# A change to a kernel

A Trainium2 kernel in raw Bass. Each change is traced through the code before it is run; then its result is given, and at the end why.

## The inputs

From the reference program:

~~~python
kernel_name = 'mk_gnn_ffn_d2_gnn_r8_db3a78'
~~~

The reference program's inputs, by name, type and shape:

~~~text
x: float32 [1250, 512]
src: int32 [20000]
dst: int32 [20000]
edge_attr_2: float32 [20000, 2]
L0_gnn_Wl: float32 [3, 512, 512]
L0_gnn_bl: float32 [3, 512]
L0_gnn_Wr: float32 [3, 512, 512]
L0_gnn_br: float32 [3, 512]
L0_gnn_We: float32 [3, 2, 512]
L0_gnn_att: float32 [3, 512]
L0_gnn_b_out: float32 [3, 512]
L0_gnn_gamma: float32 [3, 512]
L0_gnn_beta: float32 [3, 512]
L0_ffn_router_w: float32 [8, 512]
L0_ffn_w_gate: float32 [8, 512, 1024]
L0_ffn_w_up: float32 [8, 512, 1024]
L0_ffn_w_down: float32 [8, 1024, 512]
L1_gnn_W1: float32 [512, 1024]
L1_gnn_a_src1: float32 [4, 256]
L1_gnn_a_dst1: float32 [4, 256]
L1_gnn_b1: float32 [1024]
L1_gnn_W2: float32 [1024, 1024]
L1_gnn_a_src2: float32 [4, 256]
L1_gnn_a_dst2: float32 [4, 256]
L1_gnn_b2: float32 [1024]
L1_gnn_Wfc: float32 [1024, 512]
L1_gnn_bfc: float32 [512]
L1_ffn_Wr: float32 [512, 8]
L1_ffn_br: float32 [8]
L1_ffn_W1: float32 [8, 512, 256]
L1_ffn_b1: float32 [8, 256]
L1_ffn_W2: float32 [8, 256, 512]
L1_ffn_b2: float32 [8, 512]
~~~

## The kernel

This version passes the check below. Parts that the changes do not touch are left out, as marked.

~~~python
import numpy as np
import concourse.bass as bass
from concourse import mybir
from concourse.alu_op_type import AluOpType as ALU
from contextlib import ExitStack, contextmanager
F32, BF16, I32, U32 = mybir.dt.float32, mybir.dt.bfloat16, mybir.dt.int32, mybir.dt.uint32
ACT = mybir.ActivationFunctionType
AX = mybir.AxisListType
P = 128
N, E, D = 1250, 20000, 512
NT = -(-N // P)
LAST = N - (NT - 1) * P
KC = D // P
EP, EK = 125, 160
SUP = 2 * P
NSUP = (E + NT * (SUP - 1)) // SUP
TILES = 2 * NSUP
COLS = TILES + NT
UN = 8
STEPS = TILES // UN
GT = 16
GROUPS = TILES // GT
HALVES = 2 * STEPS
XW = D + 4
H, C = 4, 256
HC = H * C
HW = H * (C + 1)
# ... lines 28 to 31 left out
PICKS = 2 * NT
CHUNKS = [(0, 512), (512, 512), (1024, NT * P - 1024)]
BIG = 2.0 ** 100
SLOPE = 0.2
EPS = 1e-5
ADDS = NT + TILES * 3 // 4
assert TILES % UN == 0 and KC == 4
AT_ADP, AT_MAX0, AT_MAX1 = 7 * 512, 6 * 512, 7 * 512
IDENT, IOTA, TRI, ONES = 0, P, 2 * P, 3 * P
SUPI, GI, XI, BSEL, QSEL = 4 * P, 4 * P + NSUP, 4 * P + NSUP + NT, 4 * P + NSUP + NT + 8, 4 * P + NSUP + NT + 11
TOK = QSEL + 4
CFW = TOK + NT
SEL = 4 * P
SEL0 = SEL + UN * H
CBW = SEL0 + GT
# ... lines 47 to 73 left out
    def __init__(self, engine, sem):
        self.engine, self.sem, self.n, self.loop_at, self.per = engine, sem, 0, None, 0
    def step(self, instruction):
        instruction.then_inc(self.sem, 1)
        self.n += 1
    def settle(self):
        at = self.n if self.loop_at is None else self.loop_at * self.per + self.n
        self.engine.wait_ge(self.sem, at)
    def all_but(self, last):
        self.engine.wait_ge(self.sem, self.n - last)
    @contextmanager
    def loop(self, i, count, per):
        first = self.n
        self.loop_at, self.per = i, per
        yield
        assert self.n == first + per, (self.n - first, per)
        self.loop_at, self.n = None, first + count * per
def build(nc, a, out, stop=99):
    ctx = ExitStack()
    with ctx:
        def sb(name, shape, dtype=F32):
            return ctx.enter_context(nc.sbuf_tensor(name, shape, dtype))
        def sem(name):
            return ctx.enter_context(nc.semaphore(name))
        def dram(name, shape, dtype=F32):
            return nc.dram_tensor(name, shape, dtype).ap()
# ... lines 100 to 106 left out
        X = sb("X", [P, NT, D])
        RA = sb("RA", [P, NT * (XW + D)])
        RT = sb("RT", [P, 10 * 1280])
        RW = sb("RW", [P, 8192])
        RO = sb("RO", [P, TILES * P], BF16)
        RB = sb("RB", [P, 4 * 512])
# ... lines 113 to 124 left out
        PS = ctx.enter_context(nc.psum_tensor("PS", [P, 8 * 512], F32))
        def bank(b, w=512, k=1):
            return PS[:, b * 512:b * 512 + w]
# ... lines 128 to 131 left out
        hx4 = RA[:, 0:NT * HW].rearrange("p (n h c) -> p n h c", h=H, c=C + 1)
# ... lines 133 to 137 left out
        ident, iota, tri, ones = (cf[:, o:o + P] for o in (IDENT, IOTA, TRI, ONES))
# ... lines 139 to 141 left out
        def carve(region, n):
            v = region[:, at[0]:at[0] + n]
            at[0] += n
            return v
        GE = NT * EK
# ... lines 147 to 196 left out
        wring1 = RW[:, 1536:1536 + UN * H * P].rearrange("p (t h d) -> p t h d", t=UN, h=H)
# ... lines 198 to 232 left out
        dw = RB[:, 384:384 + 208]
# ... lines 234 to 264 left out
        s_tab = sem("s_tab")
# ... lines 266 to 275 left out
        s_slotA = sem("s_slotA")
        s_apass = sem("s_apass")
        s_nidx = sem("s_nidx")
        s_z = sem("s_z")
        s_zd = sem("s_zd")
        s_st = sem("s_st")
        s_L = sem("s_L")
        s_mx = sem("s_mx")
        s_mr = sem("s_mr")
        s_m3 = sem("s_m3")
        s_md = sem("s_md")
        s_we = sem("s_we")
        s_ex = sem("s_ex")
        s_ai = sem("s_ai")
        s_wb = sem("s_wb")
        s_wa = sem("s_wa")
        s_pb = sem("s_pb")
        s_ac = sem("s_ac")
        s_ad3 = sem("s_ad3")
        s_adp = sem("s_adp")
        s_h2 = sem("s_h2")
        s_lp = sem("s_lp")
        s_lt = sem("s_lt")
        s_ltc = sem("s_ltc")
        s_fc = sem("s_fc")
        s_fcd = sem("s_fcd")
# ... lines 302 to 327 left out
        s_ct = sem("s_ct")
        s_ctc = sem("s_ctc")
# ... lines 330 to 334 left out
        def finish(sp):
            sp.wait_ge(s_out, 1)
            sp.dma_start(out[0:(NT - 1) * P, :].rearrange("(n p) d -> p n d", p=P), X[:, 0:NT - 1, :]).then_inc(s_out, 16)
            sp.dma_start(out[(NT - 1) * P:N, :], X[0:LAST, NT - 1, :]).then_inc(s_out, 16)
            sp.wait_ge(s_out, 33)
        @block.sync
        def _(sp):
# ... lines 342 to 351 left out
            def store_rows(table, rows, before):
                for n in (0, NT // 2):
                    sp.wait_ge(s_rows, before + n + NT // 2)
                    sp.dma_start(table[n * P:(n + NT // 2) * P].rearrange("(n p) d -> p n d", p=P),
                                 rows[:, n:n + NT // 2, :]).then_inc(s_tab, 16)
            for k in range(3):
                if k:
                    sp.wait_ge(s_ac, 2 * HALVES * k + 2)
                sp.dma_start(Wl, a["L0_gnn_Wl"][k].rearrange("(c p) d -> p c d", p=P)).then_inc(s_w, 16)
                sp.dma_start(Wr, a["L0_gnn_Wr"][k].rearrange("(c p) d -> p c d", p=P)).then_inc(s_w, 16)
# ... lines 362 to 372 left out
                if k == 0:
                    sp.wait_ge(s_esp, 1)
                    sp.wait_ge(s_bt, HALVES + 2)
                sp.wait_ge(s_ev, NT * (k + 1))
                for to, c in ((we0, 0), (we1, 1)):
# ... lines 378 to 393 left out
            def load_gate_up(t, u):
                e = sp.value_load(eidx[0:1, bass.ds(t, 1)], min_val=0, max_val=E0 - 1)
                sp.dma_start(wg[u], a["L0_ffn_w_gate"][bass.ds(e, 1)].rearrange("e (c p) d -> p (e c) d", p=P)).then_inc(s_wgu[u], 16)
                sp.dma_start(wu[u], a["L0_ffn_w_up"][bass.ds(e, 1)].rearrange("e (c p) d -> p (e c) d", p=P)).then_inc(s_wgu[u], 16)
                return e
            def load_down(e, u):
                sp.dma_start(wd[u], a["L0_ffn_w_down"][bass.ds(e, 1)].rearrange("e (c p) d -> p (e c) d", p=P)).then_inc(s_wdn[u], 16)
            def super_tile0(t, u, more):
                if more:
                    sp.wait_ge(s_gu, t * HB0 + HB0)
                    e = load_gate_up(t + 2, u)
                    sp.wait_ge(s_y, t * 2 + 4)
                    load_down(e, u)
                sp.wait_ge(s_ya, t * 2 + 4)
                sp.dma_start(y_d[bass.ds(t * SUP, SUP), :].rearrange("(j p) d -> p j d", p=P), yst).then_inc(s_yst, 16)
# ... lines 409 to 421 left out
            for k in range(2):
# ... lines 423 to 426 left out
                else:
                    sp.wait_ge(s_ac, 2 * HALVES * 4 + 2)
                    sp.dma_start(W2, a["L1_gnn_W2"].rearrange("(c p) d -> p c d", p=P)).then_inc(s_w, 16)
                sp.wait_ge(s_h, NT * 5)
# ... lines 431 to 437 left out
                store_rows(hx_d[k], hx, NT * (3 + k))
            sp.wait_ge(s_ac, 2 * HALVES * 5 + 2)
            sp.dma_start(Wfc, a["L1_gnn_Wfc"].rearrange("(c p) d -> p c d", p=P)).then_inc(s_w, 16)
            if stop <= 5:
# ... lines 442 to 447 left out
            def experts1(i, again):
                for u in range(2):
                    if again:
                        sp.wait_ge(s_yy, i * (2 * NT) + u * NT)
                    sp.dma_start(we1v[u], a["L1_ffn_W1"][bass.ds(i * 2 + u, 1)].rearrange("e (c p) d -> p (e c) d", p=P)).then_inc(s_we1[u], 16)
                    sp.dma_start(we2v[u], a["L1_ffn_W2"][bass.ds(i * 2 + u, 1)].rearrange("e (c p) d -> p (e c) d", p=P)).then_inc(s_we1[u], 16)
# ... lines 454 to 458 left out
        def _(pool):
# ... lines 460 to 478 left out
            pool.sem_inc(s_pb, 4)
            def gathers(nth, sums, table, ring):
                count = (STEPS + 1) * (2 * nth + sums) + SUPS0 * (nth > 2)
                def indices(step, u):
                    src = slots[:, bass.ds(step * UN, UN), 0:1].bitcast(I32)
                    pool.tensor_copy(idxr[:, UN * u:UN * u + UN], src.rearrange("p t c -> p (t c)")).then_inc(s_idx, 1)
# ... lines 485 to 487 left out
                with pool.Fori(0, STEPS // 2) as i:
                    for u in range(2):
                        pool.wait_ge(s_idx, i * 2 + count + u + 1)
                        for q in range(4):
                            pool.wait_ge(s_pb if sums else s_slotA, i * 8 + NSUP * nth + 4 * u + q + 1)
                            pool.sem_inc(s_pass, 1)
                            if q == 3:
# ... lines 495 to 500 left out
            for k in range(3):
                pool.wait_ge(s_bias, 64 * (k + 1))
                for n in range(NT):
                    pool.wait_ge(s_tpc, NT * k + n + 1)
                    pool.tensor_tensor(hin[:, n, :], hin[:, n, :], bout, ALU.add).then_inc(s_bo, 1)
                pool.wait_ge(s_tab, 32 * (k + 1))
                pool.wait_ge(s_proj, NT * (k + 1))
                pool.wait_ge(s_slots, 16)
# ... lines 509 to 521 left out
            def tokens_of(t, u):
                pool.wait_ge(s_xt, t + 1)
                pool.sem_inc(s_pass, 1)
                pool.tensor_copy(idxr[:, 2 * u:2 * u + 2], tokens[:, bass.ds(t * 2, 2)]).then_inc(s_idx, 1)
                pool.wait_ge(s_idx, t + 6 * (STEPS + 1) + 1)
                pool.sem_inc(s_pass, 1)
                for j in (2 * u, 2 * u + 1):
                    pool.indirect_dma_start(xg[:, j, :], None, h_d,
                                            bass.IndirectOffsetOnAxis(ap=idxr[:, j:j + 1], axis=0)).then_inc(s_xg[u], 16)
# ... lines 531 to 539 left out
            if stop <= 4:
                return
            for k in range(2):
                pool.wait_ge(s_als, 16 * (k + 1))
                pool.wait_ge(s_proj, NT * (4 + k))
                gathers(3 + k, 0, als_d[k], asr[:, :, :])
                pool.wait_ge(s_slotA, NSUP * (4 + k) + 4)
                pool.wait_ge(s_tab, 32 * (4 + k))
                gathers(3 + k, 1, hx_d[k], ring1)
        @block.scalar
        def _(act):
            def root(k):
                act.wait_ge(s_var, k + 1)
                act.activation(std[:, :], mv[:, :, 1], ACT.Sqrt).then_inc(s_std, 1)
            def keep_transposed(g0, parts):
                for g in range(g0, g0 + parts * NT):
                    n, c = (g - g0) // parts, 4 * ((g - g0) % parts)
                    act.wait_ge(s_tp, g + 1)
                    act.copy(xT[:, c:c + 4, n * P:n * P + P],
                             bank(6 + g % 2).rearrange("p (c t) -> p c t", c=4)).then_inc(s_tpc, 1)
            def weights(nth, w, scaled):
                act.wait_ge(s_we, (STEPS + 1) * nth + 1)
                act.activation(w[:, TILES:COLS, :], w[:, TILES:COLS, :], ACT.Exp).then_inc(s_ex, 1)
                with act.Fori(0, STEPS) as i:
                    act.wait_ge(s_we, i + (STEPS + 1) * nth + 2)
                    act.activation(w[:, bass.ds(i * UN, UN), :], w[:, bass.ds(i * UN, UN), :], ACT.Exp).then_inc(s_ex, 1)
                    if scaled:
                        act.wait_ge(s_ex, i + (STEPS + 1) * nth + 2)
                        for h in range(2):
                            act.wait_ge(s_wb, i * 2 + HALVES * nth + h + 1)
                            act.sem_inc(s_apass, 1)
                            for u in range(4 * h, 4 * h + 4):
                                for hd in (H - 2, H - 1):
                                    last = act.activation(wring1[:, u, hd, :], wring1[:, u, H - 1, :], ACT.Copy,
                                                          scale=w[:, bass.ds(i * UN + u, 1), hd:hd + 1].rearrange("p t c -> p (t c)"))
                            last.then_inc(s_wa, 1)
            root(0)
            for k in range(3):
                keep_transposed(NT * k, 1)
                if k == 0:
                    with act.Fori(0, STEPS) as i:
                        for h in range(2):
                            act.wait_ge(s_bt, i * 2 + h + 3)
                            act.sem_inc(s_apass, 1)
                            tb = bank(h, 320).bitcast(BF16)
                            act.copy(Oht[:, bass.ds((i * 2 + h) * 512, 512)], tb[:, 0:512])
                            act.copy(eaT[:, bass.ds((i * 2 + h) * P, P)], tb[:, 512:640])
                            act.copy(RT[:, bass.ds((i * 2 + h) * 64, 64)], bank(2 + h, 64)).then_inc(s_btc, 1)
                    act.wait_ge(s_est, 1)
                    act.copy(eaTs, bank(2, 192).bitcast(BF16)).then_inc(s_esc, 1)
                with act.Fori(0, GROUPS) as g:
                    act.wait_ge(s_lt, g + GROUPS * k + 1)
                    act.copy(lpT0[0:3 * GT, :], bank(6, P)[0:3 * GT, :]).then_inc(s_ltc, 1)
                weights(k, Wt.unsqueeze(2), False)
                root(k + 1)
            if stop <= 3:
                return
            root(4)
            keep_transposed(3 * NT, 1)
            act.wait_ge(s_re, 1)
            act.activation(sm[:, 30:40], sm[:, 20:30], ACT.Exp).then_inc(s_rx, 1)
            def keep_tokens(t, u):
                act.wait_ge(s_xt, t + 3)
                for j in range(2):
                    act.copy(xgT[:, u, :, j * P:j * P + P], bank(6 + j).rearrange("p (c t) -> p c t", c=KC)).then_inc(s_xc, 1)
            def gates(t):
                for b in range(HB0):
                    act.wait_ge(s_gu, t * HB0 + b + 1)
                    act.wait_ge(s_ht, t * HB0 + b + 1)
                    act.activation(sg[:, b % 2, :], bank(2 * (b % 2), SUP), ACT.Silu).then_inc(s_sg, 1)
# ... lines 610 to 619 left out
            for k in range(2):
                for n in range(NT):
                    act.wait_ge(s_proj, NT * (3 + k) + n + 1)
                    act.copy(hx4[:, n, :, 0:C], PS[:, 1024 * (n % 2):1024 * (n % 2) + HC].rearrange("p (h c) -> p h c", h=H)).then_inc(s_h2, 1)
                with act.Fori(0, STEPS) as i:
                    act.wait_ge(s_lt, i + STEPS * k + 3 * GROUPS + 1)
# ... lines 626 to 635 left out
        def _(pe):
            mmul = nc.tensor.matmul
            def hin_block(n, c):
                return hin[:, n, c * P:c * P + P]
            def hx_block(n, c):
                return hx4[:, n, c // 2, c % 2 * P:c % 2 * P + P]
            def transposed(g0, parts, q, src):
                for g in range(g0, g0 + parts * NT):
                    n, c = (g - g0) // parts, 4 * ((g - g0) % parts)
                    pe.wait_ge(s_h, NT * q + n + 1)
                    if g >= 2:
                        pe.wait_ge(s_tpc, g - 1)
                    for j in range(4):
                        last = nc.tensor.transpose(bank(6 + g % 2)[:, j * P:j * P + P],
                                                   src(n, c + j), ident)
                    last.then_inc(s_tp, 1)
            def at_edges(i, parts, heads, to, done):
                w = 3 * heads
                for u in range(UN):
                    last = mmul(PS[:, to + u * w:to + u * w + w], Oht[:, bass.ds((i * UN + u) * P, P)],
                                parts[:, bass.ds((i * 4 + u // 2) * w, w)], start=True, stop=True)
                last.then_inc(done, 1)
            def maxima_at(i, nth, parts, heads, to):
                pe.wait_ge(s_we, i + (STEPS + 1) * nth + 1)
                at_edges(i, parts, heads, to, s_md)
            def mask(b, i, h):
                mmul(b, bigid, Oht[:, bass.ds((i * 2 + h) * 512, 512)], start=True, stop=False)
                mmul(b, negbig, onesb.unsqueeze(1).to_broadcast([P, 4, P]), start=False, stop=False)
            def masked_heads(k):
                rows = 3 * UN * H
                def transpose_parts(i, more):
                    pe.wait_ge(s_lp, i + STEPS * k + 4)
                    nc.tensor.transpose(bank(6, 64).bitcast(BF16)[0:rows, :], lp[:, 0:rows], identb).then_inc(s_lt, 1)
                    if more:
                        at_edges(i + 1, parts1, H, AT_ADP, s_adp)
                def heads_of(i):
                    for h in range(2):
                        for hd in range(H):
                            m = h * H + hd
                            pe.wait_ge(s_mr, i * (2 * H) + HALVES * (3 + H * k) + m - 1)
                            b = bank(m % 4)
                            mask(b, i, h)
                            if m == 0:
                                pe.wait_ge(s_ltc, i + STEPS * k + 3 * GROUPS + 1)
                            for j in range(4):
                                c = SEL + (4 * h + j) * H + hd
                                last = mmul(b[:, j * P:j * P + P], cb[0:rows, c:c + 1].to_broadcast([rows, P]), lpT[0:rows, :],
                                            start=False, stop=(j == 3))
                            last.then_inc(s_mx, 1)
                at_edges(0, parts1, H, AT_ADP, s_adp)
                transpose_parts(0, True)
                with pe.Fori(0, STEPS - 2) as i:
                    heads_of(i)
                    transpose_parts(i + 1, True)
                heads_of(STEPS - 2)
                transpose_parts(STEPS - 1, False)
                heads_of(STEPS - 1)
            def masked(k):
                rows = 3 * GT
                def transpose_group(g):
                    mmul(bank(6, P)[0:rows, :], lp0[:, bass.ds(g * rows, rows)], identb, start=True, stop=True).then_inc(s_lt, 1)
                def group(g):
                    for m in range(GT // 4):
                        pe.wait_ge(s_mr, g * (GT // 4) + HALVES * k + m + 1)
                        b = bank(4 + m % 2)
                        mask(b, g * 2 + m // 2, m % 2)
                        if m == 0:
                            pe.wait_ge(s_ltc, g + GROUPS * k + 1)
                        for j in range(4):
                            c = SEL0 + 4 * m + j
                            last = mmul(b[:, j * P:j * P + P], cb[0:rows, c:c + 1].to_broadcast([rows, P]), lpT0[0:rows, :],
                                        start=False, stop=(j == 3))
                        last.then_inc(s_mx, 1)
                pe.wait_ge(s_lp, k + 1)
                transpose_group(0)
                with pe.Fori(0, GROUPS - 1) as g:
                    group(g)
                    transpose_group(g + 1)
                group(GROUPS - 1)
            pe.wait_ge(s_const, 32)
            pe.wait_ge(s_tot, 1)
            mmul(bank(0, NT), tri[0:EP, 0:P], sm[0:EP, 0:NT], start=True, stop=True)
            mmul(bank(1, NT), ones[0:EP, :], sm[0:EP, 0:NT], start=True, stop=True).then_inc(s_pref, 1)
            pe.wait_ge(s_route, 1)
            pe.wait_ge(s_nidx, 1)
            pe.sem_inc(s_mr, 2)
            pe.sem_inc(s_ac, 2)
            for k in range(3):
                transposed(NT * k, 1, k, hin_block)
                pe.wait_ge(s_w, 32 * (k + 1))
                for n in range(NT):
                    pe.wait_ge(s_tpc, NT * k + n + 1)
                    if n >= 2:
                        pe.wait_ge(s_ev, NT * k + n - 1)
                    for side, w in enumerate((Wl, Wr)):
                        for c in range(KC):
                            last = mmul(bank(2 * (n % 2) + side), xT[:, c, n * P:n * P + P], w[:, c, :],
                                        start=(c == 0), stop=(c == KC - 1))
                    last.then_inc(s_proj, 1)
                if k == 0:
                    pe.wait_ge(s_ev, NT)
                    pe.sem_inc(s_btc, 2)
                    pe.sem_inc(s_bt, 2)
                    with pe.Fori(0, STEPS) as i:
                        for h in range(2):
                            pe.wait_ge(s_oh, i * 2 + h + 1)
# ... lines 742 to 751 left out
                            last.then_inc(s_bt, 1)
                    pe.wait_ge(s_btc, HALVES + 2)
                    pe.wait_ge(s_esp, 1)
                    for j in range(3):
# ... lines 756 to 793 left out
                def sums(i, more):
                    if more:
                        maxima_at(i + 1, k, parts0, 1, AT_MAX0)
                    for h in range(2):
                        pe.wait_ge(s_wb, i * 2 + HALVES * k + h + 1)
                        for q in range(2):
                            pe.wait_ge(s_g[2 * h + q], i * 32 + 32 * (STEPS * (2 * k + 1) + 1))
                            pe.wait_ge(s_ac, i * 4 + 2 * HALVES * k + 2 * h + q + 1)
                            for j in range(2):
                                u = 4 * h + 2 * q + j
# ... lines 804 to 813 left out
            def router(q):
                for n in range(NT):
                    pe.wait_ge(s_tpc, q + n + 1)
                    for c in range(KC):
                        last = mmul(bank(4)[:, 8 * n:8 * n + 8], xT[:, c, n * P:n * P + P], rw[:, c, :],
                                    start=(c == 0), stop=(c == KC - 1))
                last.then_inc(s_rt, 1)
# ... lines 821 to 830 left out
            def transpose_tokens(t, u, fill):
                pe.wait_ge(s_xg[u], fill * 32)
                for j in range(2):
                    for c in range(KC):
                        last = nc.tensor.transpose(bank(6 + j)[:, c * P:c * P + P], xg[:, 2 * u + j, c * P:c * P + P], ident)
                last.then_inc(s_xt, 1)
# ... lines 837 to 864 left out
            for k in range(2):
# ... lines 866 to 881 left out
                def head_sums(i, more):
                    for h in range(2):
                        pe.wait_ge(s_wa, i * 2 + HALVES * k + h + 1)
                        for q in range(2):
                            pe.wait_ge(s_g[2 * h + q], i * 32 + 32 * (STEPS * (7 + 2 * k) + 1))
                            pe.wait_ge(s_ac, i * 4 + 2 * HALVES * (3 + k) + 2 * h + q + 1)
                            ahead = more and h == 0 and q == 1
                            if ahead:
                                maxima_at(i + 1, 3 + k, parts1, H, AT_MAX1)
                            for hd in range(H):
                                if ahead and hd == H - 1:
                                    pe.wait_ge(s_we, i + (STEPS + 1) * (3 + k) + 3)
                                for j in range(2):
                                    u = 4 * h + 2 * q + j
                                    last = mmul(bank(4 * q + hd, C + 1), wring1[:, u, hd, :],
                                                ring1[:, u, (C + 1) * hd:(C + 1) * hd + C + 1], start=(j == 0), stop=(j == 1))
                            last.then_inc(s_pb, 1)
                with pe.Fori(0, STEPS - 1) as i:
                    head_sums(i, True)
                head_sums(STEPS - 1, False)
# ... lines 902 to 905 left out
                if n >= 2:
                    pe.wait_ge(s_fcd, n - 1)
                for c in range(8):
                    last = mmul(bank(n % 2), xT[:, c, n * P:n * P + P], Wfc[:, c, :], start=(c == 0), stop=(c == 7))
                last.then_inc(s_fc, 1)
            if stop <= 5:
                return
            transposed(9 * NT, 1, 7, hin_block)
            pe.wait_ge(s_rwl, 16 * 5)
            router(9 * NT)
            pe.wait_ge(s_dw, 2)
            for n in range(NT):
                if n >= 2:
                    pe.wait_ge(s_ctc, n - 1)
                nc.tensor.transpose(bank(6 + n % 2)[:, 0:P], dw[:, 8 * n:8 * n + P], ident).then_inc(s_ct, 1)
                pe.wait_ge(s_ctc, n + 1)
                if n >= 2:
                    pe.wait_ge(s_cbd, n - 1)
                mmul(bank(4 + n % 2), cwT[:, n % 2, :], b2p, start=True, stop=True).then_inc(s_cb, 1)
            pe.wait_ge(s_cbd, NT)
            pe.sem_inc(s_hd, 2)
            pe.sem_inc(s_yd, 2)
            pe.sem_inc(s_yy, NT)
            with pe.Fori(0, E1 // 2) as i:
                for u in range(2):
                    pe.wait_ge(s_we1[u], i * 32 + 32)
                    for b in range(6):
# ... lines 933 to 946 left out
        def _(dve):
            v = nc.vector
            S = Steps(dve, s_dve)
            do, settle = S.step, S.settle
            def norm_stats(src):
                for n in range(NT):
                    do(v.bn_stats(st[:, n, :], src[:, n, :]))
                settle()
                for n in range(NT):
                    do(v.bn_aggr(mv[:, n, :], st[:, n, :]))
                settle()
                v.tensor_scalar(mv[:, :, 1], mv[:, :, 1], EPS, None, ALU.add).then_inc(s_var, 1)
            def root_back(k):
                dve.wait_ge(s_std, k + 1)
                do(v.reciprocal(rstd[:, :], std[:, :]))
                settle()
            def layer_norm(k):
                norm_stats(X)
                root_back(k)
                for n in range(NT):
                    v.tensor_scalar(hin[:, n, :], X[:, n, :], mv[:, n, 0:1], rstd[:, n:n + 1],
                                    ALU.subtract, ALU.mult).then_inc(s_h, 1)
            def split(dst3, src, rest):
                do(v.tensor_copy(dst3[0], src))
                settle()
                do(v.tensor_tensor(rest, src, dst3[0], ALU.subtract))
                settle()
                do(v.tensor_copy(dst3[1], rest))
                settle()
                do(v.tensor_tensor(dst3[2], rest, dst3[1], ALU.subtract))
                settle()
# ... lines 978 to 1047 left out
            def ring_logits(k):
# ... lines 1049 to 1057 left out
                with dve.Fori(0, STEPS) as i:
                    for h in range(2):
                        done = i * UN + COLS * k + NT + 4 * h
                        added = i * 6 + ADDS * k + NT + 3 * h
                        def add(j, used):
                            dve.wait_ge(s_z, done + j + 1)
                            dve.wait_ge(s_st, used)
                            v.tensor_tensor(zr[:, (h + j) % 2, :], bank(j), ring0[:, 4 * h + j, 0:D], ALU.add).then_inc(s_zd, 1)
                        def logit(j, z):
                            v.scalar_tensor_tensor(zr[:, (h + j) % 2, :] if j < 3 else junk, z, 0.0, att, ALU.max, ALU.mult,
                                                   accum_out=Rt[:, bass.ds(i * UN + 4 * h + j, 1)]).then_inc(s_st, 1)
                        def rows_used(pair):
                            u = 4 * h + 2 * pair
                            v.tensor_copy(Lal[:, bass.ds(i * UN + u, 2)], ring0[:, u:u + 2, D]).then_inc(s_slotA, 1)
# ... lines 1072 to 1085 left out
                        rows_used(1)
            def maxima(i, at, heads, first, banks):
                for h in range(2):
                    for hd in range(heads):
                        kk = h * heads + hd
                        dve.wait_ge(s_mx, i * (2 * heads) + at + kk + 3)
                        v.tensor_reduce(Mx[:, hd, bass.ds(i * 4 + 2 * h, 2)],
                                        bank(first + kk % banks).rearrange("p (s t) -> p s t", s=2), AX.X, ALU.max).then_inc(s_mr, 1)
            def to_supers(tmp, values, parts, whole, heads, done):
                w = whole.rearrange("p (s h) -> p s h", h=heads)
                for hd in range(heads):
                    do(v.tensor_tensor(tmp, values[:, :, hd:hd + 1].to_broadcast([P, NT, NSUP]), gneg[:, :, :], ALU.add))
                    settle()
                    do(v.tensor_reduce(w[:, :, hd], tmp.rearrange("p n s -> p s n"), AX.X, ALU.max))
                    settle()
                of = parts.rearrange("p (s h b) -> p s h b", h=heads, b=3)
                split([of[:, :, :, b] for b in range(3)], w, w)
                v.tensor_copy(sm[:, 0:1], sm[:, 1:2]).then_inc(done, 1)
            def at_edge(to, heads):
                return PS[:, to:to + UN * 3 * heads].rearrange("p (t h b) -> p t h b", h=heads, b=3)
            def exponents(i, nth, to, logits, w):
                at = bass.ds(i * UN, UN)
                dve.wait_ge(s_md, i + STEPS * nth + 1)
                do(v.tensor_reduce(w[:, at, :], at_edge(to, w.shape[2]), AX.X, ALU.add))
                settle()
                do(v.tensor_tensor(w[:, at, :], logits[:, at, :], w[:, at, :], ALU.subtract))
                settle()
                v.tensor_scalar(w[:, at, :], w[:, at, :], 0.0, None, ALU.min).then_inc(s_we, 1)
            def node_maxima(tmp, parts, whole, own, heads):
                for hd in range(heads):
                    do(v.tensor_tensor(tmp, Mx[:, hd, :].unsqueeze(1).to_broadcast([P, NT, NSUP]), gneg[:, :, :], ALU.add))
                    settle()
                    do(v.tensor_reduce(mm[:, :, hd], tmp, AX.X, ALU.max))
                    settle()
                do(v.tensor_tensor(mm[:, :, 0:heads], mm[:, :, 0:heads], own, ALU.max))
                settle()
                to_supers(tmp, mm, parts, whole, heads, s_m3)
            for k in range(3):
# ... lines 1124 to 1136 left out
                if k == 0:
# ... lines 1138 to 1144 left out
                    with dve.Fori(0, STEPS) as i:
                        for h in range(2):
# ... lines 1147 to 1149 left out
                            v.tensor_copy(ohr[:, h, 4, :], epf.bitcast(BF16)[:, bass.ds((i * 2 + h) * P, P)]).then_inc(s_oh, 1)
                    dve.wait_ge(s_btc, HALVES + 2)
                    for c in range(2):
                        whole = easum[:, :, 9 * c]
# ... lines 1154 to 1190 left out
                dve.wait_ge(s_st, COLS * (k + 1))
                dve.wait_ge(s_slotA, NSUP * (k + 1) + 4)
                do(v.scalar_tensor_tensor(Rt, Rt, 1.0 - SLOPE, Lal[:, :], ALU.mult, ALU.add))
                settle()
                do(v.scalar_tensor_tensor(Rt, slots[:, :, 2], sm[:, 92:93], Rt, ALU.mult, ALU.add))
                settle()
                v.scalar_tensor_tensor(Rt, slots[:, :, 3], sm[:, 93:94], Rt, ALU.mult, ALU.add).then_inc(s_L, 1)
                dve.wait_ge(s_L, k + 1)
                group = lambda r: r.rearrange("p (g j) -> p g j", j=GT)
                of = lp0.rearrange("p (g b j) -> p g b j", b=3, j=GT)
                split([of[:, :, b, :] for b in range(3)], group(Rt[:, 0:TILES]), group(lrest0))
                v.tensor_copy(sm[:, 0:1], sm[:, 1:2]).then_inc(s_lp, 1)
                with dve.Fori(0, STEPS) as i:
                    maxima(i, HALVES * k, 1, 4, 2)
                dve.wait_ge(s_mr, HALVES * (k + 1) + 2)
                dve.wait_ge(s_L, k + 1)
                node_maxima(tmp880, parts0, whole0, Rt[:, TILES:COLS].unsqueeze(2), 1)
                v.tensor_tensor(Wt[:, TILES:COLS], Rt[:, TILES:COLS], mm[:, :, 0], ALU.subtract).then_inc(s_we, 1)
                R3, W3 = Rt.unsqueeze(2), Wt.unsqueeze(2)
                exponents(0, k, AT_MAX0, R3, W3)
                dve.wait_ge(s_ex, (STEPS + 1) * k + 1)
                dve.wait_ge(s_tab, 32 * (k + 1))
                for n in range(NT):
                    do(v.tensor_scalar(xlx[:, n, 0:D + 2], xlx[:, n, 0:D + 2], Wt[:, TILES + n:TILES + n + 1], None, ALU.mult))
                settle()
                def weigh(i, h):
                    t = i * UN + 4 * h
                    dve.wait_ge(s_ex, i + (STEPS + 1) * k + 2)
                    for j in range(4):
                        last = v.tensor_scalar(wring[:, 4 * h + j, :], iota, slots[:, bass.ds(t + j, 1), 1:2].rearrange("p t c -> p (t c)"),
                                               Wt[:, bass.ds(t + j, 1)], ALU.is_equal, ALU.mult)
                    last.then_inc(s_wb, 1)
                for h in range(2):
                    weigh(0, h)
                def add_sums(i, more):
                    if more:
                        exponents(i + 1, k, AT_MAX0, R3, W3)
                    for h in range(2):
                        for q in range(2):
                            s = 2 * h + q
                            n = dve.value_load(nidx[0:1, bass.ds(i * 4 + s, 1)], min_val=0, max_val=NT - 1)
                            sums = RA[:, bass.ds(n * XW, D + 2)]
                            dve.wait_ge(s_pb, i * 4 + 2 * HALVES * k + s + 5)
                            dve.wait_ge(s_ac, i * 4 + 2 * HALVES * k + s + 2)
                            v.tensor_tensor(sums, sums, PS[:, 1024 * q:1024 * q + D + 2], ALU.add).then_inc(s_ac, 1)
                        if more:
# ... lines 1237 to 1239 left out
                add_sums(STEPS - 1, False)
                dve.wait_ge(s_ac, 2 * HALVES * (k + 1) + 2)
                do(v.tensor_scalar(sm[:, 0:NT], xlx[:, :, D + 1], 1e-16, None, ALU.add))
                settle()
# ... lines 1244 to 1273 left out
            def two_best(count):
                for n in range(NT):
                    do(v.max(v8[:, n, :], lg[:, n, :]))
                settle()
                for n in range(NT):
                    do(v.max_index(i8[:, n, :], v8[:, n, :], lg[:, n, :]))
                settle()
                do(v.tensor_copy(i8f, i8))
                settle()
            def place(first, second):
                eight = cf[:, XI:XI + 8].unsqueeze(1).to_broadcast([P, NT, 8])
                for to, c, val in ((dwv, 0, first), (dw2, 1, second)):
                    do(v.tensor_tensor(to, eight, i8f[:, :, c:c + 1].to_broadcast([P, NT, 8]), ALU.is_equal))
                    settle()
                    do(v.tensor_tensor(to, to, val.to_broadcast([P, NT, 8]), ALU.mult))
                    settle()
                v.tensor_tensor(dwv, dwv, dw2, ALU.add).then_inc(s_dw, 1)
# ... lines 1291 to 1349 left out
            def hidden_and_out(t):
                for b in range(HB0):
                    dve.wait_ge(s_sg, t * HB0 + b + 1)
                    if b == 0:
                        dve.wait_ge(s_y, t * 2 + 2)
                    v.tensor_tensor(hidden[:, b, :], sg[:, b % 2, :], bank(2 * (b % 2) + 1, SUP), ALU.mult).then_inc(s_ht, 1)
                dve.wait_ge(s_yst, t * 16 + 16)
                for j in range(2):
                    dve.wait_ge(s_y, t * 2 + j + 3)
                    v.tensor_copy(yst[:, j, :], bank(4 + j)).then_inc(s_ya, 1)
# ... lines 1360 to 1374 left out
            for k in range(2):
# ... lines 1376 to 1407 left out
                    do(v.tensor_tensor(rest, e8, parts[0], ALU.subtract))
                    settle()
                    do(v.tensor_copy(parts[1], rest))
                    settle()
                    v.tensor_tensor(parts[2], rest, parts[1], ALU.subtract).then_inc(s_lp, 1)
                edge_logits(0)
                with dve.Fori(0, STEPS - 1) as i, S.loop(i, STEPS - 1, 5):
                    dve.wait_ge(s_lt, i + STEPS * k + 3 * GROUPS + 1)
                    edge_logits(i + 1)
                    maxima(i, HALVES * (3 + H * k), H, 0, 4)
                maxima(STEPS - 1, HALVES * (3 + H * k), H, 0, 4)
                dve.wait_ge(s_lp, STEPS * (k + 1) + 3)
                dve.wait_ge(s_mr, HALVES * (3 + H * (k + 1)) + 2)
                node_maxima(tmp1, parts1, whole1, Et[:, TILES:COLS, :], H)
                v.tensor_tensor(Ew[:, TILES:COLS, :], Et[:, TILES:COLS, :], mm[:, :, :], ALU.subtract).then_inc(s_we, 1)
                exponents(0, 3 + k, AT_MAX1, Et, Ew)
                dve.wait_ge(s_ex, (STEPS + 1) * (3 + k) + 1)
                dve.wait_ge(s_tab, 32 * (4 + k))
                for n in range(NT):
                    for hd in range(H):
                        do(v.tensor_scalar(hx4[:, n, hd, :], hx4[:, n, hd, :],
                                           Ew[:, TILES + n, hd:hd + 1], None, ALU.mult))
                settle()
                def weigh1(i, h):
                    t = i * UN + 4 * h
                    dve.wait_ge(s_ex, i + (STEPS + 1) * (3 + k) + 2)
                    for j in range(4):
                        node = slots[:, bass.ds(t + j, 1), 1:2].rearrange("p t c -> p (t c)")
                        v.tensor_scalar(wring1[:, 4 * h + j, H - 1, :], iota, node, None, ALU.is_equal)
                        for hd in range(H - 2):
                            last = v.tensor_scalar(wring1[:, 4 * h + j, hd, :], iota,
                                                   slots[:, bass.ds(t + j, 1), 1:2].rearrange("p t c -> p (t c)"),
                                                   Ew[:, bass.ds(t + j, 1), hd:hd + 1].rearrange("p t c -> p (t c)"), ALU.is_equal, ALU.mult)
                    last.then_inc(s_wb, 1)
                for h in range(2):
                    weigh1(0, h)
                def add_head_sums(i, more):
                    for h in range(2):
                        for q in range(2):
                            if more and h == 0 and q == 0:
                                exponents(i + 1, 3 + k, AT_MAX1, Et, Ew)
                            s = 2 * h + q
                            n = dve.value_load(nidx[0:1, bass.ds(i * 4 + s, 1)], min_val=0, max_val=NT - 1)
                            sums = RA[:, bass.ds(n * HW, HW)].rearrange("p (h c) -> p h c", h=H)
                            dve.wait_ge(s_pb, i * 4 + 2 * HALVES * (3 + k) + s + 5)
                            dve.wait_ge(s_ac, i * 4 + 2 * HALVES * (3 + k) + s + 2)
                            v.tensor_tensor(sums, sums, PS[:, 2048 * q:2048 * q + 2048].rearrange("p (h c) -> p h c", h=H)[:, :, 0:C + 1],
                                            ALU.add).then_inc(s_ac, 1)
                        if more:
                            weigh1(i + 1, h)
                with dve.Fori(0, STEPS - 1) as i, S.loop(i, STEPS - 1, 2):
                    add_head_sums(i, True)
                add_head_sums(STEPS - 1, False)
                dve.wait_ge(s_ac, 2 * HALVES * (4 + k) + 2)
                do(v.reciprocal(mm[:, :, :], hx4[:, :, :, C]))
                settle()
                for n in range(NT):
                    for hd in range(H):
                        do(v.scalar_tensor_tensor(hx4[:, n, hd, 0:C], hx4[:, n, hd, 0:C], mm[:, n, hd:hd + 1],
                                                  gb[:, C * hd:C * hd + C], ALU.mult, ALU.add))
                    if n:
                        S.all_but(H)
                        v.tensor_scalar(hx4[:, n - 1, :, 0:C], hx4[:, n - 1, :, 0:C], 0.0, None, ALU.max).then_inc(s_h, 1)
                settle()
                v.tensor_scalar(hx4[:, NT - 1, :, 0:C], hx4[:, NT - 1, :, 0:C], 0.0, None, ALU.max).then_inc(s_h, 1)
            for n in range(NT):
                dve.wait_ge(s_fc, n + 1)
# ... lines 1475 to 1500 left out
            for n in range(NT):
                dve.wait_ge(s_ct, n + 1)
                v.tensor_copy(cwT[:, n % 2, :], bank(6 + n % 2, P)).then_inc(s_ctc, 1)
                dve.wait_ge(s_cb, n + 1)
                v.tensor_tensor(X[:, n, :], X[:, n, :], bank(4 + n % 2), ALU.add).then_inc(s_cbd, 1)
# ... lines 1506 to 1519 left out
def attr_parts(v, do, settle, to, slots, rest, n):
    for c in range(2):
        src = slots[:, :, 2 + c]
        for a in range(3):
            cols = [to[:, :, c * 9 + a * 3 + b] for b in range(3)]
            for col in cols:
                do(v.tensor_copy(col, src))
            settle()
            if a < 2:
                do(v.tensor_tensor(rest, src, cols[0], ALU.subtract))
                settle()
                src = rest
_SHAPED = ("x", "src", "dst", "edge_attr_2", "L0_gnn_Wl", "L0_gnn_bl", "L0_gnn_Wr", "L0_gnn_br", "L0_gnn_We", "L0_gnn_att",
# ... lines 1533 to 1535 left out
def kernel(**inputs):
# ... lines 1537 to 1557 left out
    a = {k: nc.dram_tensor(f"in_{k}", v.shape, mybir.dt.from_np(v.dtype), kind="ExternalInput").ap() for k, v in arrays.items()}
    out = nc.dram_tensor("out", (N, D), F32, kind="ExternalOutput").ap()
# ... lines 1560 to 1563 left out
~~~

## The check

Each version is built for the chip and then run in the instruction-level simulator with its race detector on. The run must end, and the outputs must be finite and agree with the reference within bounds. A version can fail by a data race, a semaphore race, a deadlock, NaN or inf, wrong values, a read of memory that it has not written, or a refusal by the build. The simulator fills memory that was never written with NaN and refuses most reads of bytes that still belong to an earlier tile.

## Change 1, to the kernel above

~~~diff
--- before.py
+++ after.py
@@ -286,7 +286,7 @@
         s_md = sem("s_md")
         s_we = sem("s_we")
         s_ex = sem("s_ex")
-        s_ai = sem("s_ai")
+        s_self = sem("s_self")
         s_wb = sem("s_wb")
         s_wa = sem("s_wa")
         s_pb = sem("s_pb")
@@ -560,19 +560,33 @@
             def weights(nth, w, scaled):
                 act.wait_ge(s_we, (STEPS + 1) * nth + 1)
                 act.activation(w[:, TILES:COLS, :], w[:, TILES:COLS, :], ACT.Exp).then_inc(s_ex, 1)
-                with act.Fori(0, STEPS) as i:
+                def exponentials(i):
                     act.wait_ge(s_we, i + (STEPS + 1) * nth + 2)
                     act.activation(w[:, bass.ds(i * UN, UN), :], w[:, bass.ds(i * UN, UN), :], ACT.Exp).then_inc(s_ex, 1)
-                    if scaled:
-                        act.wait_ge(s_ex, i + (STEPS + 1) * nth + 2)
-                        for h in range(2):
-                            act.wait_ge(s_wb, i * 2 + HALVES * nth + h + 1)
-                            act.sem_inc(s_apass, 1)
-                            for u in range(4 * h, 4 * h + 4):
-                                for hd in (H - 2, H - 1):
-                                    last = act.activation(wring1[:, u, hd, :], wring1[:, u, H - 1, :], ACT.Copy,
-                                                          scale=w[:, bass.ds(i * UN + u, 1), hd:hd + 1].rearrange("p t c -> p (t c)"))
-                            last.then_inc(s_wa, 1)
+                def scale(i):
+                    act.wait_ge(s_ex, i + (STEPS + 1) * nth + 2)
+                    for h in range(2):
+                        act.wait_ge(s_wb, i * 2 + HALVES * nth + h + 1)
+                        act.sem_inc(s_apass, 1)
+                        for u in range(4 * h, 4 * h + 4):
+                            for hd in (H - 2, H - 1):
+                                last = act.activation(wring1[:, u, hd, :], wring1[:, u, H - 1, :], ACT.Copy,
+                                                      scale=w[:, bass.ds(i * UN + u, 1), hd:hd + 1].rearrange("p t c -> p (t c)"))
+                        last.then_inc(s_wa, 1)
+                if not scaled:
+                    with act.Fori(0, STEPS) as i:
+                        exponentials(i)
+                    return
+                exponentials(0)
+                act.wait_ge(s_tab, 32 * (1 + nth))
+                for n in range(NT):
+                    for hd in (H - 2, H - 1):
+                        last = act.activation(hx4[:, n, hd, :], hx4[:, n, hd, :], ACT.Copy, scale=w[:, TILES + n, hd:hd + 1])
+                last.then_inc(s_self, 1)
+                scale(0)
+                with act.Fori(1, STEPS) as i:
+                    exponentials(i)
+                    scale(i)
             root(0)
             for k in range(3):
                 keep_transposed(NT * k, 1)
@@ -672,7 +686,7 @@
                     for h in range(2):
                         for hd in range(H):
                             m = h * H + hd
-                            pe.wait_ge(s_mr, i * (2 * H) + HALVES * (3 + H * k) + m - 1)
+                            pe.wait_ge(s_mr, i * (2 * H) + HALVES * (3 + H * k) + m + 1)
                             b = bank(m % 4)
                             mask(b, i, h)
                             if m == 0:
@@ -697,7 +711,7 @@
                 def group(g):
                     for m in range(GT // 4):
                         pe.wait_ge(s_mr, g * (GT // 4) + HALVES * k + m + 1)
-                        b = bank(4 + m % 2)
+                        b = bank(m)
                         mask(b, g * 2 + m // 2, m % 2)
                         if m == 0:
                             pe.wait_ge(s_ltc, g + GROUPS * k + 1)
@@ -718,7 +732,7 @@
             mmul(bank(1, NT), ones[0:EP, :], sm[0:EP, 0:NT], start=True, stop=True).then_inc(s_pref, 1)
             pe.wait_ge(s_route, 1)
             pe.wait_ge(s_nidx, 1)
-            pe.sem_inc(s_mr, 2)
+            pe.sem_inc(s_mr, 4)
             pe.sem_inc(s_ac, 2)
             for k in range(3):
                 transposed(NT * k, 1, k, hin_block)
@@ -915,9 +929,11 @@
             router(9 * NT)
             pe.wait_ge(s_dw, 2)
             for n in range(NT):
-                if n >= 2:
-                    pe.wait_ge(s_ctc, n - 1)
-                nc.tensor.transpose(bank(6 + n % 2)[:, 0:P], dw[:, 8 * n:8 * n + P], ident).then_inc(s_ct, 1)
+                for m in ((0, 1) if n == 0 else (n + 1,)):
+                    if m >= 2:
+                        pe.wait_ge(s_ctc, m - 1)
+                    if m < NT:
+                        nc.tensor.transpose(bank(6 + m % 2)[:, 0:P], dw[:, 8 * m:8 * m + P], ident).then_inc(s_ct, 1)
                 pe.wait_ge(s_ctc, n + 1)
                 if n >= 2:
                     pe.wait_ge(s_cbd, n - 1)
@@ -1200,9 +1216,10 @@
                 of = lp0.rearrange("p (g b j) -> p g b j", b=3, j=GT)
                 split([of[:, :, b, :] for b in range(3)], group(Rt[:, 0:TILES]), group(lrest0))
                 v.tensor_copy(sm[:, 0:1], sm[:, 1:2]).then_inc(s_lp, 1)
-                with dve.Fori(0, STEPS) as i:
-                    maxima(i, HALVES * k, 1, 4, 2)
-                dve.wait_ge(s_mr, HALVES * (k + 1) + 2)
+                with dve.Fori(0, STEPS // 2) as i:
+                    for u in range(2):
+                        maxima(i * 2 + u, HALVES * k, 1, 2 * u, 2)
+                dve.wait_ge(s_mr, HALVES * (k + 1) + 4)
                 dve.wait_ge(s_L, k + 1)
                 node_maxima(tmp880, parts0, whole0, Rt[:, TILES:COLS].unsqueeze(2), 1)
                 v.tensor_tensor(Wt[:, TILES:COLS], Rt[:, TILES:COLS], mm[:, :, 0], ALU.subtract).then_inc(s_we, 1)
@@ -1417,14 +1434,14 @@
                     maxima(i, HALVES * (3 + H * k), H, 0, 4)
                 maxima(STEPS - 1, HALVES * (3 + H * k), H, 0, 4)
                 dve.wait_ge(s_lp, STEPS * (k + 1) + 3)
-                dve.wait_ge(s_mr, HALVES * (3 + H * (k + 1)) + 2)
+                dve.wait_ge(s_mr, HALVES * (3 + H * (k + 1)) + 4)
                 node_maxima(tmp1, parts1, whole1, Et[:, TILES:COLS, :], H)
                 v.tensor_tensor(Ew[:, TILES:COLS, :], Et[:, TILES:COLS, :], mm[:, :, :], ALU.subtract).then_inc(s_we, 1)
                 exponents(0, 3 + k, AT_MAX1, Et, Ew)
                 dve.wait_ge(s_ex, (STEPS + 1) * (3 + k) + 1)
                 dve.wait_ge(s_tab, 32 * (4 + k))
                 for n in range(NT):
-                    for hd in range(H):
+                    for hd in range(H - 2):
                         do(v.tensor_scalar(hx4[:, n, hd, :], hx4[:, n, hd, :],
                                            Ew[:, TILES + n, hd:hd + 1], None, ALU.mult))
                 settle()
@@ -1441,6 +1458,7 @@
                     last.then_inc(s_wb, 1)
                 for h in range(2):
                     weigh1(0, h)
+                dve.wait_ge(s_self, k + 1)
                 def add_head_sums(i, more):
                     for h in range(2):
                         for q in range(2):
~~~

### Trace

1. Hunks in order.
 - (a) Semaphore `s_ai` is replaced by `s_self`.
 - (b) `weights` (ACT) is split into `exponentials` and `scale`. The scaled case peels trip 0 and adds 20 in-place Copy activations on `hx4[:, n, hd, :]` for hd 2 and 3, with scale `w[:, TILES + n, hd:hd + 1]`, then `s_self`.
 - (c) The `masked_heads` wait on `s_mr` goes from `m - 1` to `m + 1`.
 - (d) `masked` moves from banks 4 and 5 to banks 0..3.
 - (e) The `s_mr` preload goes from 2 to 4.
 - (f) The final `dw` transposes run one ahead, in banks 6 and 7.
 - (g) The DVE maxima loop is unrolled by two with first bank `2 * u`, and its end wait becomes `+ 4`.
 - (h) The second end wait becomes `+ 4`, and the DVE self scaling covers only heads 0 and 1.
 - (i) DVE waits on `s_self` before `add_head_sums`.

2. Constants: NT = 10, NSUP = 22550 // 256 = 88, TILES = 176, COLS = 186, STEPS = 22, GROUPS = 11, HALVES = 44.

3. (a) Does anything still use `s_ai`? No printed line does. Parts of the kernel are left out, so only that much can be said.

4. (d), (e), (g): do producer and consumer agree on the bank? PE group g, block m writes `bank(m)`. DVE takes step 2i+u, half h, from `bank(first + kk % banks)` = 2u + h. For g = 0 this gives banks 0, 1, 2, 3 against m = 0..3; g = 5 and g = 10 repeat it. The `s_mx` wait is (2i+u)*2 + 44k + h + 3, the former value for the same step, so its base is unchanged.

5. Is reuse of a bank guarded? PE waits for `g * 4 + 44k + m + 1` with a preload of 4. Item T needs T - 3 reductions done, and its bank's previous item is T - 4, whose completion makes exactly T - 3. Items 0..3 pass at once with values 1..4, and item 4 needs 5, the first reduction. The last item of k = 0, T = 43, needs 44, or 40 reductions; item 39 used its bank. DVE's end wait of 44(k+1) + 4 means all reductions are done. This closes.

6. Are banks 0..3 free when `masked` starts? `ring_logits` reads `bank(j)`, j = 0..3, on DVE. PE waits `pe.wait_ge(s_lp, k + 1)`, and DVE raises it after `dve.wait_ge(s_st, COLS * (k + 1))`, with `logit` consuming what `add` read. At the other end, `sums` writes from bank 0 only after `s_wb`, which `weigh` raises after DVE's wait on `s_mr`. PE lines between these points are partly left out; the printed ones conflict with nothing.

7. (c) Old: T - 1 against base 2, or T - 3 reductions. New: T + 1 against base 4, again T - 3. With `bank(m % 4)` this is four-deep reuse. The prior total is 44 * (3 + 4k), and (h) ends at 44 * (3 + 4(k+1)) + 4. This closes.

8. (f) At n = 0, transposes 0 and 1 go to banks 6 and 7. At n = 1, m = 2 waits `s_ctc` >= 1, so copy 0 has left bank 6. At n = 8, m = 9 waits for 8, so copy 7 has left bank 7. At n = 9, m = 10 only waits for 9. All ten are issued. Can it stall? DVE copy n needs `s_ct` n + 1 and, from its previous trip, `s_cb` n, and PE has issued both before it waits for `s_ctc` n + 1. `cwT` slot n % 2 is rewritten two trips later, after `s_cb`. The largest read, 72 + 128 = 200 columns, fits the 208 of `dw`. This closes.

9. (b), (h), (i): division of heads. DVE scales heads 0 and 1, ACT heads 2 and 3, each C + 1 columns wide, disjoint. Both wait for the row store: DVE at 32 * (4 + k), ACT at 32 * (1 + nth). The scaled call is not printed, but `s_we` offsets (STEPS + 1) * (3 + k) require nth = 3 + k, giving the same value. `add_head_sums` reads all heads only after `s_self` >= k + 1. ACT is strict FIFO, so the increment on the last Copy covers the twenty. Copy with a [P,1] fp32 scale is already a form used in `scale`.

10. Could the order deadlock? ACT needs `s_we` at + 2, raised by `exponents(0, ...)` before DVE waits on `s_self`, and `s_tab`, which depends on the store. `scale(0)` needs `s_wb` from `weigh1(0, h)`, also ahead of the `s_self` wait. `Fori(1, STEPS)` continues with i = 1..21, and the formulas are unchanged. The DVE `S.loop` checks count relative to their start, so fewer `do` calls before them do no harm. No cycle.

11. Who writes the new scale operand `w[:, TILES + n, hd:hd + 1]`? ACT itself: `act.activation(w[:, TILES:COLS, :], w[:, TILES:COLS, :], ACT.Exp).then_inc(s_ex, 1)`. With nth = 3 it raises `s_ex` to 23*3 + 1 = 70. What orders the read after that write? `exponentials(0)` waits `s_we` >= 71, then issues an Exp on columns 0..7, raising `s_ex` to 71. Next comes `act.wait_ge(s_tab, 128)`, then the Copies. No ACT wait on `s_ex` stands between. The first is `act.wait_ge(s_ex, i + (STEPS + 1) * nth + 2)` in `scale(0)`, after all twenty reads.

12. Is there an indirect order? `s_we` = 71 is raised in DVE's `exponents(0, 3 + k, ...)`, which precedes `dve.wait_ge(s_ex, (STEPS + 1) * (3 + k) + 1)`, so it does not carry the self exponential's completion. `s_tab` counts row stores, which `store_rows` gates on `s_rows`, with no dependence on `s_ex` in the printed lines. Neither supplies the edge.

13. Does program order on ACT suffice? The Trainium skill's VectorE page says same-engine read-after-write needs a semaphore and measured a ScalarE accumulator output read stale as the next op's scale. It also says one intervening DVE op removed the stale value in measurement, and one Exp does intervene here. That is timing, not an ordering edge. The kernel itself waits in such places: `scale` waits on `s_ex` for its own Exp, and DVE uses `S.all_but(H)` with at least four instructions between writer and reader.

14. Ranking: the unordered ACT write and read of `w[:, TILES:COLS, :]` is present on every schedule, first met at nth = 3. Everything else traced closes. The values would probably still be right in simulation, so the forecast is a report by the race detector, a data race in SBUF. The doubt left is whether the detector accepts in-order ACT issue as an order.

Verdict before the run: it fails with a data race (chance of passing: 20 in 100).

### Result

The version failed with a data race.

~~~text
RaceCondition: Single-core race (core 0)
READ(RW) without proper synchronization with prior op WRITE(RW) which is Activation instruction #495, but this READ is only synchronized with Activation instructions through #494.
Prior Instruction I-2447 : ACT Activation wait:S[s_we]>=70 out=[dt.float32@RW_set+1472:[[8192, 128], [1, 40]]] in=[dt.float32@RW_set+1472:[[8192, 128], [1, 40]], 0, 1, 0] func=ActivationFunctionType.Exp  update:S[s_ex]++1
Current Instruction I-2451 : ACT Activation wait:S[s_tab]>=128 out=[dt.float32@RA_set+514:[[10280, 128], [1, 257]]] in=[dt.float32@RA_set+514:[[10280, 128], [1, 257]], 0, dt.float32@RW_set+1474:[[8192, 128], [1, 1]], 0] func=ActivationFunctionType.Copy 
~~~

## Trying a fix

Step 11 found this: at nth = 3, I-2451 holds only `s_tab` >= 128 and reads `RW_set+1474`, inside the 40 elements from `RW_set+1472` that I-2447 writes. A wait on `s_ex` must precede the twenty Copies; the existing one in `scale(0)` comes too late.

~~~diff
--- before.py
+++ after.py
@@ -579,4 +579,5 @@
                     return
                 exponentials(0)
+                act.wait_ge(s_ex, (STEPS + 1) * nth + 2)
                 act.wait_ge(s_tab, 32 * (1 + nth))
                 for n in range(NT):
~~~

At nth = 3 the new wait asks for 71: 70 from the self exponential and one from `exponentials(0)`, both issued earlier by ACT. All twenty Copies then follow the write they read, and the same holds at nth = 4. No count changes, and no cycle forms, since neither Exp depends on `s_self`. The remaining risk is a left-out line that relies on the old `s_mr` preload or shares banks 0 to 3; the printed lines show no such conflict. Chance of passing: 88 in 100.

The patched version passed the check.

The run confirms that the wait supplies the missing order at nth = 3 and 4; the patched version was not run on a chip. It cures the fault with slightly more order than needed: the Copies also wait for the Exp of `exponentials(0)`, whose output they do not read. "neither Exp depends on `s_self`" is false at nth = 4, where both follow DVE's wait for `s_self` >= 1; neither needs 2. Hunks (c) to (g) were run only together, so the pass does not test any of them alone.

## Why change 1 failed

The rule is the one that the race detector applies: issue after an earlier ACT instruction does not order a read after that instruction's write has completed, so the read needs a wait or an explicit drain that brings this order, here a wait on `s_ex` that counts the write. Before the change the self weights were scaled into `hx4` by DVE alone, behind `dve.wait_ge(s_ex, (STEPS + 1) * (3 + k) + 1)`.

On a chip the harm is unclear: another Exp intervenes between the write and the read. Not run on a chip.

The trace in hindsight. The forecast of a data race was right, and steps 11 to 13 decided it; they hold.

Recounted: 23 * 3 + 1 = 70 and 32 * (1 + 3) = 128. The first result settles step 14's doubt: the detector does not take in-order issue on ACT as an order. Step 9 inferred nth = 3 + k for an unprinted call, and the printed waits confirm it for k = 0. Step 6 rested partly on left-out PE lines; the patched version keeps that bank change and passes.

To carry over. When a computation moves onto the engine that produces its operand, check that the read is ordered after the producer's completion, by this engine's own wait on its semaphore, by an explicit drain of this engine, or through a wait on another engine that leads to the read, since the cross-engine wait that used to cover the read does not move with it.
